# A change to a kernel

A Trainium2 kernel in raw Bass. Each change is traced through the code before it is run; then its result is given, and at the end why.

## The inputs

From the reference program:

~~~python
kernel_name = 'mk_audio_tower_d1_tok_aud1d768_r4_552327'
~~~

The reference program's inputs, by name, type and shape:

~~~text
x: float32 [4, 120000]
L0_tok_cw0: float32 [128, 1, 10]
L0_tok_cb0: float32 [128]
L0_tok_gw0: float32 [128]
L0_tok_gb0: float32 [128]
L0_tok_cw1: float32 [128, 128, 3]
L0_tok_cb1: float32 [128]
L0_tok_gw1: float32 [128]
L0_tok_gb1: float32 [128]
L0_tok_cw2: float32 [128, 128, 3]
L0_tok_cb2: float32 [128]
L0_tok_gw2: float32 [128]
L0_tok_gb2: float32 [128]
L0_tok_cw3: float32 [128, 128, 3]
L0_tok_cb3: float32 [128]
L0_tok_gw3: float32 [128]
L0_tok_gb3: float32 [128]
L0_tok_cw4: float32 [128, 128, 3]
L0_tok_cb4: float32 [128]
L0_tok_gw4: float32 [128]
L0_tok_gb4: float32 [128]
L0_tok_cw5: float32 [128, 128, 2]
L0_tok_cb5: float32 [128]
L0_tok_gw5: float32 [128]
L0_tok_gb5: float32 [128]
L0_tok_pw: float32 [192, 128]
L0_tok_pb: float32 [192]
L0_attn_W_qkv: float32 [192, 576]
L0_attn_W_proj: float32 [192, 192]
L0_attn_b_proj: float32 [192]
L0_attn_proj_mat: float32 [44, 16]
L0_ffn_w_fc: float32 [768, 192]
L0_ffn_b_fc: float32 [768]
L0_ffn_w_proj: float32 [192, 768]
L0_ffn_b_proj: float32 [192]
L0_ffn_alpha_e: float32 [3]
L0_ffn_alpha_r: float32 [3]
~~~

## The kernel

This version passes the check below. Parts that the changes do not touch are left out, as marked.

~~~python
import math
from contextlib import ExitStack
import numpy as np
import concourse.bass as bass
from concourse import mybir
ALU = mybir.AluOpType
ACT = mybir.ActivationFunctionType
AX_X = mybir.AxisListType.X
F32 = mybir.dt.float32
F16 = mybir.dt.float16
I32 = mybir.dt.int32
GELU = ACT.Gelu_apprx_tanh
B = 4
L = 120000
C = 128
P = 125
SP = L // P
K0, S0 = 10, 5
ROWS = [SP // S0 >> n for n in range(6)]
VALID = [P * r - 1 for r in ROWS]
XW = SP + S0
CH = 4
CS = CH * S0
CW = CS + S0
NCH = SP // CS
TK = 4 * CW
UR = 8
UC = UR * P
OC = UC // 2
TAPS = [K0, 3, 3, 3, 3, 2]
EPS = 1e-5
BUFR = UR + 2
PL = BUFR * P
R = ROWS[5]
E = 192
E1 = E - C
HEADS, HD, M = 12, 16, 44
FE = HEADS * M
FA = 8 * M
GR = HEADS // 2
VW = HD + 1
HID = 768
HT = HID // C
HALF = R * P // 2
NORM = 1.0 / math.sqrt(math.sqrt(HD))
RATIO = 1.0 / math.sqrt(M)
FEPS = 1e-4
EMBEDS, RATIOS = (96, 144, 192), (2, 3, 4)
SEG = ((0, 96), (96, 144), (144, 192))
class Slot:
    def __init__(self, stream, layer, batch, j, rows=UR, final=False):
        self.stream, self.layer, self.batch, self.j, self.rows, self.final = stream, layer, batch, j, rows, final
        self.par = j % 2
def plan():
    slots, loops = [], []
    def a(b, j):
        return Slot("A", 1, b, j)
    def layer_b(n, b):
        return [Slot("B", n, b, j) for j in range(ROWS[n - 1] // UR)] + [Slot("B", n, b, ROWS[n - 1] // UR, final=True)]
    def a_end(b):
        return Slot("A", 1, b, ROWS[0] // UR, final=True)
    def loop(body, times):
        first = len(slots)
        for i in range(times):
            slots.extend(body(i))
        size = (len(slots) - first) // times
        if times > 3:
            loops.append((first + size, size, times - 2))
    na = ROWS[0] // UR
    loop(lambda i: [a(0, 2 * i), a(0, 2 * i + 1)], na // 2)
    slots.append(a_end(0))
    for b in range(1, B):
        l2, l3, l4 = (layer_b(n, b - 1) for n in (2, 3, 4))
        loop(lambda i: [a(b, 2 * i), l2[2 * i], a(b, 2 * i + 1), l2[2 * i + 1]], 6)
        slots.extend([l2[12], a(b, 12)])
        loop(lambda i: [l3[2 * i], a(b, 13 + 2 * i), l3[2 * i + 1], a(b, 14 + 2 * i)], 3)
        slots.extend([l3[6], a(b, 19), l4[0], a(b, 20), l4[1], a(b, 21), l4[2], a(b, 22), l4[3], a(b, 23)])
        slots.extend([Slot("B", 5, b - 1, 0), Slot("B", 5, b - 1, 1, rows=4), a_end(b)])
    l2, l3, l4 = (layer_b(n, B - 1) for n in (2, 3, 4))
    loop(lambda i: l2[2 * i:2 * i + 2], 6)
    slots.append(l2[12])
    loop(lambda i: l3[2 * i:2 * i + 2], 3)
    slots.append(l3[6])
    slots.extend(l4)
    slots.extend([Slot("B", 5, B - 1, 0), Slot("B", 5, B - 1, 1, rows=4)])
    return slots, loops
def number(slots):
    g = h = l0 = gn = 0
    last = {}
    finals = {}
    for s, u in enumerate(slots):
        u.c = s
        u.g, u.l0, u.nxt, u.bank = 0, 0, None, s % 2
        if not u.final:
            u.g = g
            u.slot_g = g % 2
            g += 1
        if u.stream == "A" and not u.final:
            u.l0 = l0
            l0 += 1
        u.head = not u.final and u.j == 0
        u.last_of_layer = u.final or (u.layer == 5 and u.j == 1)
        u.size = P if u.final else u.rows * P // 2
    by = {"A": [u for u in slots if u.stream == "A"], "B": [u for u in slots if u.stream == "B"]}
    for st in by.values():
        units = [u for u in st if not u.final]
        for n, u in enumerate(units):
            u.nxt = units[n + 1] if n + 1 < len(units) and units[n + 1].j == u.j + 1 and u.layer != 5 else None
            prev = [v for v in st if v.c < u.c]
            same = [v for v in prev if (not v.final and v.par == u.par)]
            u.buf_free = same[-1].c + 1 if same else 0
            if same:
                for v in prev:
                    if v.final and v.c > same[-1].c and (v.j - 1) % 2 == u.par:
                        u.buf_free = max(u.buf_free, v.c + 1)
            u.all_before = prev[-1].c + 1 if prev else 0
            u.nxt_g = u.nxt.g + 1 if u.nxt is not None else 0
            u.l0_wait = units[n - 2].g + 1 if u.stream == "A" and n >= 2 else 0
    ends = {(u.layer, u.batch): u for u in slots if u.last_of_layer}
    for u in slots:
        u.before, u.after, u.gn, u.tail = [], [], None, 0
    for u in slots:
        if u.last_of_layer:
            u.gn = gn
            gn += 1
        u.need_halo = 0
    lead = slots[:2]
    for u in slots:
        u.coef_need = 1 if u.layer == 1 else ends[(u.layer - 1, u.batch)].gn + 2
        u.n_stats = u.j + 1
    for u in slots:
        if u.final or u in lead:
            continue
        at = u.c - 2
        dep = ends.get((u.layer - 1, u.batch)) if u.layer > 1 else None
        if dep is not None and dep.c >= at:
            slots[dep.c].after.append(u)
        else:
            slots[at].before.append(u)
    issued = len(lead)
    for u in slots:
        issued += len(u.before)
        u.read = issued - 1
        issued += len(u.after)
    for u in slots:
        u.tails = []
    for u in slots:
        if not u.final and u.nxt is not None:
            slots[max(u.c, u.nxt.c - 2)].tails.append(u)
    order = []
    for u in lead:
        order.append(("head", u)) if u.head else None
    for u in slots:
        for v in u.before:
            if v.head and v.layer != 5:
                order.append(("head", v))
        for v in u.tails:
            order.append(("tail", v))
        for v in u.after:
            if v.head and v.layer != 5:
                order.append(("head", v))
    for n, (kind, u) in enumerate(order):
        if kind == "head":
            u.head_copy = n + 1
        else:
            u.tail = n + 1
    for st in by.values():
        units = [u for u in st if not u.final]
        for n, u in enumerate(units):
            u.need_halo = 0
            if u.layer != 5 and u.j == 1:
                u.need_halo = units[n - 1].head_copy
            elif u.layer != 5 and u.j >= 2:
                u.need_halo = units[n - 2].tail
            u.halo_read = 0
            same = [v for v in units[:n] if v.par == u.par]
            if same:
                v = same[-1]
                m = units.index(v)
                reads = []
                if v.head and v.layer != 5:
                    reads.append(v.head_copy)
                if m >= 1 and units[m - 1].nxt is v:
                    reads.append(units[m - 1].tail)
                u.halo_read = max(reads, default=0)
    return lead, gn
def moved(u, i, later):
    v = Slot(u.stream, u.layer, u.batch, u.j + i * (later.j - u.j), u.rows, u.final)
    v.par, v.size, v.head, v.nxt, v.last_of_layer = u.par, u.size, u.head, u.nxt, u.last_of_layer
    v.bank, v.slot_g = u.c % 2, u.g % 2
    v.c = u.c + i * (later.c - u.c)
    v.g = u.g + i * (later.g - u.g)
    v.buf_free = u.buf_free + i * (later.buf_free - u.buf_free)
    v.need_halo = u.need_halo + i * (later.need_halo - u.need_halo)
    v.halo_read = u.halo_read + i * (later.halo_read - u.halo_read)
    v.nxt_g = u.nxt_g + i * (later.nxt_g - u.nxt_g)
    v.l0 = u.l0 + i * (later.l0 - u.l0)
    v.l0_wait = u.l0_wait + i * (later.l0_wait - u.l0_wait)
    v.read = u.read + i * (later.read - u.read)
    v.gn, v.tails = None, [v]
    return v
def take(eng, slots, loops, work):
    s = 0
    spans = {first: (size, times) for first, size, times in loops}
    while s < len(slots):
        if s in spans:
            size, times = spans[s]
            with eng.Fori(0, times) as i:
                for k in range(size):
                    t, later = slots[s + k], slots[s + size + k]
                    work(moved(t, i, later), [moved(x, i, y) for x, y in zip(t.before, later.before)], [])
            s += size * times
        else:
            t = slots[s]
            work(t, t.before, t.after)
            s += 1
def is_zero(n):
    return isinstance(n, int) and n == 0
def is_low(n, least):
    return isinstance(n, int) and n < least
def needs(t, p):
    return not t.final and t.layer == p.layer + 1 and t.batch == p.batch and t.head
def audio_tower(nc, x, w, par, t_in, out):
    slots, loops = plan()
    lead, n_gn = number(slots)
    outer, ctx = ExitStack(), ExitStack()
    h5 = outer.enter_context(nc.sbuf_tensor("h5", [C, B, R * P], F32))
    sb = lambda name, shape, dt=F32: ctx.enter_context(nc.sbuf_tensor(name, shape, dt))
    psum = lambda name, shape, dt=F32: ctx.enter_context(nc.psum_tensor(name, shape, dt))
    sem = lambda name: ctx.enter_context(nc.semaphore(name))
    y = [None] + [sb(f"y{n}", [C, (ROWS[n] + (n < 5)) * P]) for n in range(1, 6)]
    place = [0]
    def early(words):
        place[0] += words
        return y[1][:, place[0] - words:place[0]]
    wn = [early(C * TAPS[n] if n else K0 + 2) for n in range(6)]
    wn[0] = wn[0][:, 0:K0]
    wh = early(C * 3 // 2).bitcast(F16)
    wl = early(C * 3 // 2).bitcast(F16)
# ... lines 240 to 275 left out
    coef0 = sb("coef0", [C, B, 2])
    coef = sb("coef", [C, 6, 2])
    p_l0 = psum("p_l0", [C, 4, 512])
    p_y = psum("p_y", [C, 2, 512])
# ... lines 280 to 291 left out
    l0_done, gelu_done, hi_done, lo_done, halo_done = sem("l0_done"), sem("gelu_done"), sem("hi_done"), sem("lo_done"), sem("halo_done")
    conv_done, evac_done = sem("conv_done"), sem("evac_done")
    gn_stat, gn_group, gn_var, gn_pow, gn_coef = sem("gn_stat"), sem("gn_group"), sem("gn_var"), sem("gn_pow"), sem("gn_coef")
    emb_done = sem("emb_done")
    block = ctx.enter_context(nc.Block())
    def buf(t, parts, ap, off=0):
        row = 1
        for d in t.shape[1:]:
            row *= d
        return bass.AP(t, off, [[row, parts]] + ap)
    def ring_rows(u, plane, row, ap):
        return buf(ring[u.stream], C, ap, off=(u.par * 2 + plane) * PL + row * P)
    def first_row(u):
        return [[P, CH], [CH * P, 2], [1, P]] if u.stream == "A" else [[1, u.rows * P]]
    def split_ap(t, u):
        return buf(t, C, [[2 * P, CH], [P, 2], [1, P]] if u.stream == "A" else [[1, u.rows * P]], off=u.slot_g * UC)
    def y_out(u):
        return y[u.layer][:, bass.ds(u.j * OC, u.size)]
    @block.sync
    def _(sp):
        sp.wait_ge(halo0, 1)
        for b in range(B):
            for p0, p1, n in ((0, 112, XW), (112, P - 1, XW), (P - 1, P, SP)):
                sp.dma_start(xs[p0:p1, b, 0:n], bass.AP(x.tensor, b * L + p0 * SP, [[SP, p1 - p0], [1, n]])).then_inc(loaded_x, 16)
        sp.dma_start(xlast[:, :, :], bass.AP(x.tensor, L - S0, [[0, C], [L, B], [1, S0]])).then_inc(loaded_x, 16)
    @block.gpsimd
    def _(pool):
# ... lines 319 to 336 left out
        def power(n, v):
            pool.wait_ge(gn_var, n)
            pool.tensor_tensor(v, v, mhalf[:, 0:v.shape[1]], ALU.pow).then_inc(gn_pow, 1)
        power(1, gs[:, 0:B])
        for t in slots:
            if t.gn is not None:
                power(t.gn + 2, gs[:, 0:1])
    @block.scalar
    def _(act):
        for n in range(6):
            act.dma_start(wn[n][:, :], w[n]).then_inc(loaded_w[n], 16)
        for n in range(6):
            for k in range(3):
                act.dma_start(pars[:, n, k:k + 1], par[n][k].rearrange("(c o) -> c o", o=1)).then_inc(loaded_p, 16)
        for n in range(6):
            act.wait_ge(w_turned, n + 1)
            if n == 0:
                nc.scalar.copy(w0T16[:, :, :], p_m16[0:TK, 0:CH * C].rearrange("p (i c) -> p i c", i=CH)).then_inc(w_kept, 1)
            else:
                nc.scalar.copy(wT[n][:, :, :, :], p_m16[:, 0:2 * TAPS[n] * C]
                         .rearrange("p (s k c) -> p s k c", s=2, k=TAPS[n])).then_inc(w_kept, 1)
        act.wait_ge(w_turned, 7)
        nc.scalar.copy(w0T[:, :, :], p_m[0:CW, 0:CH * C].rearrange("p (i c) -> p i c", i=CH)).then_inc(w_kept, 1)
        def gelu(u):
            if u.head:
                act.wait_ge(gn_coef, u.coef_need)
            if u.stream == "A":
                act.wait_ge(l0_done, u.l0 + 1)
                src = p_l0[:, 2 * u.par:2 * u.par + 2, 0:2 * CH * P // 2]
                cf = coef0[:, u.batch, :]
                dst = buf(geluf, C, [[UC // 2, 2], [1, UC // 2]], off=u.slot_g * UC)
            else:
                src = y[u.layer - 1][:, bass.ds(u.j * UC + P, u.rows * P)]
                cf = coef[:, u.layer - 1, :]
                dst = geluf[:, u.slot_g, 0:u.rows * P]
            if not is_low(u.g, 2):
                act.wait_ge(hi_done, u.g - 1)
                act.wait_ge(lo_done, u.g - 1)
            nc.scalar.activation(dst, src, GELU, bias=cf[:, 1:2], scale=cf[:, 0:1]).then_inc(gelu_done, 1)
            if not is_zero(u.buf_free):
                act.wait_ge(conv_done, u.buf_free)
            if not is_zero(u.halo_read):
                act.wait_ge(halo_done, u.halo_read)
            act.wait_ge(gelu_done, u.g + 1)
            nc.scalar.copy(ring_rows(u, 0, 2, first_row(u)), split_ap(geluf, u)).then_inc(hi_done, 1)
        for u in lead:
            gelu(u)
        def work(t, before, after):
            for u in before:
                gelu(u)
            act.wait_ge(conv_done, t.c + 1)
            act.wait_ge(gelu_done, t.read)
            if t.layer == 5 and t.head and t.batch:
                act.wait_ge(emb_done, t.batch)
            nc.scalar.copy(y_out(t), p_y[:, t.bank, 0:t.size]).then_inc(evac_done, 1)
            if t.layer == 5 and t.last_of_layer:
                act.wait_ge(gn_coef, t.gn + 2)
                nc.scalar.activation(h5[:, t.batch, :], y[5][:, :], GELU, bias=coef[:, 5, 1:2], scale=coef[:, 5, 0:1]).then_inc(emb_done, 1)
            for u in after:
                gelu(u)
        take(act, slots, loops, work)
    @block.vector
    def _(v):
        chain = [0]
        def link(ins):
            chain[0] += 1
            ins.then_inc(dve, 1)
            v.wait_ge(dve, chain[0])
        v.memset(xs[:, :, SP:XW], 0.0).then_inc(halo0, 1)
        v.memset(ones[:, :], 1.0).then_inc(made_ident, 1)
        v.memset(big[:, :], 0.0)
        v.memset(w0pad[:, :, :], 0.0)
        link(v.memset(w0pad16[:, :, :], 0.0))
        for n in range(6):
            v.wait_ge(loaded_w[n], 16)
            v.tensor_reduce(big[:, n:n + 1], wn[n][:, :], AX_X, ALU.max, apply_absolute_value=True)
        v.wait_ge(loaded_x, 16 * (3 * B + 1))
        link(v.tensor_reduce(big[0:P, 6:6 + B], xs, AX_X, ALU.max, apply_absolute_value=True))
        v.tensor_copy(bigall[:, 0:6], big[:, 0:6]).then_inc(made_big, 1)
        v.wait_ge(made_big, 1)
        v.wait_ge(all_big, 1)
        link(v.tensor_scalar(bigall[:, :], bigall[:, :], 1e-30, None, ALU.max))
        link(v.tensor_scalar(pow2[:, :].bitcast(I32), bigall[:, :].bitcast(I32), 0x7F800000, None, ALU.bitwise_and))
        link(v.reciprocal(inv2[:, :], pow2[:, :]))
        v.tensor_scalar(up[:, 0:6], inv2[:, 0:6], 16.0, None, ALU.mult)
        v.tensor_scalar(up[:, 6:6 + B], inv2[:, 6:6 + B], 64.0, None, ALU.mult)
        v.tensor_scalar(unscale[:, 6:6 + B], pow2[:, 6:6 + B], 1.0 / 64, None, ALU.mult)
        link(v.tensor_scalar(unscale[:, 0:6], pow2[:, 0:6], 1.0 / 16, None, ALU.mult))
        v.tensor_tensor(unscale2[:, :], unscale[:, 0:6], unscale[:, 0:6], ALU.mult)
        link(v.tensor_scalar(unscale[:, 6:6 + B], unscale[:, 6:6 + B], unscale[:, 0:1], None, ALU.mult))
        link(v.tensor_scalar(w0h[:, :], wn[0][:, :], up[:, 0:1], None, ALU.mult))
        link(v.scalar_tensor_tensor(out=w0l[:, :], in0=wn[0][:, :], scalar=up[:, 0:1], in1=w0h[:, :], op0=ALU.mult, op1=ALU.subtract))
        for part, t in ((0, w0h), (1, w0l)):
            for s in range(2):
                v.tensor_copy(buf(w0pad16, C, [[TK + 4 * S0, CH], [4, K0]], off=2 * part + s),
                              buf(t, C, [[0, CH], [1, K0]]))
        v.tensor_copy(buf(w0pad, C, [[CW + S0, CH], [1, K0]]), buf(y[1], C, [[0, CH], [1, K0]])).then_inc(w_split, 1)
# ... lines 434 to 449 left out
        for b in range(B):
            last = v.tensor_tensor_reduce(out=energy[:, b, :], in0=w0pad[:, :, :].rearrange("p i s -> p (i s)"), in1=p_y[:, 0, b * CH * CW:(b + 1) * CH * CW],
                                   scale=1.0, scalar=0.0, op0=ALU.mult, op1=ALU.add, accum_out=acc[:, 0, b:b + 1])
        link(last)
        v.wait_ge(u_done, 2)
        for b in range(B):
            v.tensor_tensor_reduce(out=energy[:, b, :].rearrange("p (i s) -> p i s", i=CH), in0=w0pad[:, :, :],
                                   in1=bass.AP(p_m, b * CW, [[512, C], [0, CH], [1, CW]]),
                                   scale=1.0, scalar=0.0, op0=ALU.mult, op1=ALU.add, accum_out=acc[:, 1, b:b + 1])
            last = v.tensor_tensor_reduce(out=xlast[:, b, :], in0=wn[0][:, 0:S0], in1=xlast[:, b, :],
                                          scale=1.0, scalar=0.0, op0=ALU.mult, op1=ALU.add, accum_out=acc[:, 2, b:b + 1])
        link(last)
        link(v.tensor_tensor(acc[:, 3, :], acc[:, 2, :], acc[:, 2, :], ALU.mult))
# ... lines 463 to 470 left out
        link(v.tensor_tensor(acc[:, 2, :], acc[:, 2, :], acc[:, 2, :], ALU.mult))
        v.tensor_tensor(stat0[:, :, 1], acc[:, 2, :], acc[:, 3, :], ALU.add).then_inc(gn_stat, 1)
        def coefs(n, cnt, layer, group, out_scale, out_bias, un):
            a, t, m = gs[:, 0:cnt], gs[:, 4:4 + cnt], gs[:, 8:8 + 2 * cnt]
            mean, square = m[:, 0:2 * cnt:2], m[:, 1:2 * cnt:2]
            v.wait_ge(gn_group, n)
            link(v.tensor_copy(m, group))
            link(v.tensor_tensor(t, mean, mean, ALU.mult))
            link(v.tensor_tensor(t, square, t, ALU.subtract))
            v.tensor_scalar(a, t, 0.0, EPS, ALU.max, ALU.add).then_inc(gn_var, 1)
            v.wait_ge(gn_pow, n)
            link(v.tensor_scalar(a, a, pars[:, layer, 1:2], None, ALU.mult))
            link(v.tensor_tensor(t, mean, a, ALU.mult))
            link(v.tensor_scalar(t, t, -1.0, pars[:, layer, 2:3], ALU.mult, ALU.add))
            v.tensor_tensor(out_scale, a, un, ALU.mult)
            v.scalar_tensor_tensor(out=out_bias, in0=a, scalar=pars[:, layer, 0:1], in1=t, op0=ALU.mult, op1=ALU.add).then_inc(gn_coef, 1)
            v.wait_ge(gn_coef, n)
        coefs(1, B, 0, p_m[:, 128:128 + 2 * B], coef0[:, :, 0], coef0[:, :, 1], unscale[:, 6:6 + B])
        def keep_chunks(k, b):
            v.wait_ge(t_mm, b * NCH // 2 + k + 1)
            v.tensor_copy(buf(x0T, TK, [[1, 2 * P]], off=(b % 2) * NCH * P + k * 2 * P), p_t[0:TK, 0:2 * P]).then_inc(t_kept, 1)
        with v.Fori(0, NCH // 2) as k:
            keep_chunks(k, 0)
        def low(u):
            v.wait_ge(hi_done, u.g + 1)
            v.wait_ge(gelu_done, u.g + 1)
            nc.vector.tensor_tensor(ring_rows(u, 1, 2, first_row(u)), split_ap(geluf, u),
                                    ring_rows(u, 0, 2, first_row(u)), ALU.subtract).then_inc(lo_done, 1)
            if u.head and u.layer != 5:
                v.wait_ge(lo_done, u.g + 1)
                if u.all_before:
                    v.wait_ge(conv_done, u.all_before)
                src = ring[u.stream]
                nc.vector.tensor_copy(wrap[u.stream][:, :, :], buf(src, C, [[PL, 2], [1, P]], off=u.par * 2 * PL + 2 * P))
                nc.vector.tensor_copy(buf(src, C, [[PL, 2], [1, 2 * P]], off=(1 - u.par) * 2 * PL),
                                      buf(src, C, [[PL, 2], [1, 2 * P]], off=u.par * 2 * PL + UR * P)).then_inc(halo_done, 1)
        for u in lead:
            low(u)
        def work(t, before, after):
            for u in before:
                low(u)
            for m in t.tails:
                v.wait_ge(conv_done, m.c + 1)
                v.wait_ge(lo_done, m.nxt_g)
                src = ring[m.stream]
                nc.vector.tensor_copy(buf(src, C, [[PL, 2], [1, 2 * P]], off=m.par * 2 * PL),
                                      buf(src, C, [[PL, 2], [1, 2 * P]], off=(1 - m.par) * 2 * PL + UR * P)).then_inc(halo_done, 1)
            v.wait_ge(evac_done, t.c + 1)
            skip = P if (t.head and t.layer != 5) else 0
            size = t.size - (1 if t.last_of_layer else 0)
            stats = nc.vector.bn_stats(bst[t.stream][:, bass.ds(t.j * 6, 6)], y[t.layer][:, bass.ds(t.j * OC + skip, size - skip)])
            if t.stream == "A" and not t.final and t.batch + 1 < B:
                keep_chunks(t.j, t.batch + 1)
            if t.gn is not None:
                n = t.layer
                link(stats)
                link(v.bn_aggr(mv[:, :], bst[t.stream][:, 0:6 * (t.n_stats)]))
                link(v.tensor_scalar(gs[:, 0:1], mv[:, 0:1], unscale[:, n:n + 1], pars[:, n, 0:1], ALU.mult, ALU.add))
                link(v.tensor_tensor(gs[:, 4:5], gs[:, 0:1], gs[:, 0:1], ALU.mult))
                v.scalar_tensor_tensor(out=gs[:, 1:2], in0=mv[:, 1:2], scalar=unscale2[:, n:n + 1], in1=gs[:, 4:5],
                                       op0=ALU.mult, op1=ALU.add).then_inc(gn_stat, 1)
                coefs(t.gn + 2, 1, n, p_m[:, 0:2], coef[:, n, 0:1], coef[:, n, 1:2], unscale[:, n:n + 1])
            for u in after:
                low(u)
        take(v, slots, loops, work)
    @block.tensor
    def _(pe):
        pe.wait_ge(made_ident, 3)
        pe.wait_ge(w_split, 1)
        for i in range(CH):
            last = pe.transpose(p_m16[0:TK, i * C:(i + 1) * C], w0pad16[:, i, :], ident16[:, :])
        last.then_inc(w_turned, 1)
        for n in range(1, 6):
            pe.wait_ge(w_split, n + 1)
            pe.wait_ge(w_kept, n)
            for s, t in enumerate((wh, wl)):
                for k in range(TAPS[n]):
                    at = (s * TAPS[n] + k) * C
                    last = pe.transpose(p_m16[:, at:at + C], t[:, k:TAPS[n] * C:TAPS[n]], ident16[:, :])
            last.then_inc(w_turned, 1)
        pe.wait_ge(w_kept, 6)
        for i in range(CH):
            last = pe.transpose(p_m[0:CW, i * C:(i + 1) * C], w0pad[:, i, :], ident[:, :])
        last.then_inc(w_turned, 1)
        pe.wait_ge(x_split, 2 * B)
        for b in range(B):
            for c in range(NCH):
                xc = xs[:, b, c * CS:c * CS + CW]
                last = pe.matmul(p_t[0:CW, b * CW:(b + 1) * CW], xc, xc, start=(c == 0), stop=(c == NCH - 1))
        last.then_inc(g_done, 1)
        pe.wait_ge(g_kept, 1)
        pe.wait_ge(w_kept, 7)
        for b in range(B):
            for i in range(CH):
                at = (b * CH + i) * CW
                last = pe.matmul(p_y[:, 0, at:at + CW], w0T[:, i, :], gram[:, b, :], start=True, stop=True)
        last.then_inc(u_done, 1)
        pe.matmul(p_m[:, 0:B * CW], ones[0:P, :], xsum[:, :, :].rearrange("p b s -> p (b s)"), start=True, stop=True).then_inc(u_done, 1)
# ... lines 569 to 571 left out
        def turn_chunks(k, b):
            n = b * NCH // 2 + k
            pe.wait_ge(t_kept, n) if not is_zero(n) else None
            for c in range(2):
                last = pe.matmul(p_t[0:TK, c * P:(c + 1) * P],
                                 buf(x16, P, [[1, TK]], off=b * 4 * XW + k * (8 * CS) + c * 4 * CS),
                                 ident16[0:P, 0:P], start=True, stop=True)
            last.then_inc(t_mm, 1)
# ... lines 580 to 582 left out
        def first(u):
            pe.wait_ge(t_kept, u.batch * NCH // 2 + u.j + 1)
            if not is_zero(u.l0_wait):
                pe.wait_ge(gelu_done, u.l0_wait)
            for i in range(CH):
                last = pe.matmul(p_l0[:, 2 * u.par + i // 2, (i % 2) * 2 * P:(i % 2 + 1) * 2 * P], w0T16[:, i, :],
                                 buf(x0T, TK, [[1, 2 * P]], off=(u.batch % 2) * NCH * P + u.j * 2 * P), start=True, stop=True)
            last.then_inc(l0_done, 1)
        for u in lead:
            first(u)
        def conv(t):
            n = t.layer
            if not t.final:
                pe.wait_ge(lo_done, t.g + 1)
            if not is_zero(t.need_halo):
                pe.wait_ge(halo_done, t.need_halo)
            if not is_low(t.c, 2):
                pe.wait_ge(evac_done, t.c - 1)
            out = p_y[:, t.bank, 0:t.size]
            if t.final:
                src, q = ring[t.stream], (t.j - 1) % 2
                ops = []
                for k in range(3):
                    for wp, xp in ((0, 0), (0, 1), (1, 0)):
                        if k < 2:
                            rhs, o = buf(src, C, [[1, P]], off=(q * 2 + xp) * PL + (UR + k) * P), p_y[:, t.bank, 0:P]
                        else:
                            rhs, o = wrap[t.stream][:, xp, 1:P], p_y[:, t.bank, 0:P - 1]
                        ops.append((o, wT[n][:, wp, k, :], rhs))
            else:
                half = t.rows // 2
                base = 2 if n == 5 else 0
                ops = [(out, wT[n][:, wp, k, :], ring_rows(t, xp, base + k, [[2 * P, half], [1, P]]))
                       for k in range(TAPS[n]) for wp, xp in ((0, 0), (0, 1), (1, 0))]
            for m, (o, lhs, rhs) in enumerate(ops):
                last = pe.matmul(o, lhs, rhs, start=(m == 0), stop=(m == len(ops) - 1))
            last.then_inc(conv_done, 1)
        def group(t):
            pe.wait_ge(gn_stat, t.gn + 2)
            pe.matmul(p_m[:, 0:2], quad[:, :], gs[:, 0:2], start=True, stop=True).then_inc(gn_group, 1)
        pending = []
        def work(t, before, after):
            for u in before:
                if u.stream == "A":
                    first(u)
            if pending and needs(t, pending[0]):
                group(pending.pop())
            conv(t)
            if t.stream == "A" and not t.final and t.batch + 1 < B:
                turn_chunks(t.j, t.batch + 1)
            if pending:
                group(pending.pop())
            if t.gn is not None:
                pending.append(t)
            for u in after:
                if u.stream == "A":
                    first(u)
        take(pe, slots, loops, work)
        if pending:
            group(pending.pop())
    ctx.close()
    with ExitStack() as ctx:
        transformer(nc, ctx, h5, t_in, out)
    outer.close()
class Tick:
    def __init__(self, sem, per, base=0):
        self.sem, self.per, self.base, self.at = sem, per, base, 0
    def wait(self, eng, b, n):
        eng.wait_ge(self.sem, b * self.per + (self.base + n))
def transformer(nc, ctx, h5, w, out):
    sb = lambda name, shape, dt=F32: ctx.enter_context(nc.sbuf_tensor(name, shape, dt))
    sem = lambda name: ctx.enter_context(nc.semaphore(name))
    bank = ctx.enter_context(nc.psum_tensor("bank", [C, 8, 512], F32))
    pwn = [sb("pwn0", [C, C]), sb("pwn1", [E1, C])]
    pwT = sb("pwT", [C, E])
    wqkv = [sb("wqkv0", [C, 3 * E]), sb("wqkv1", [E1, 3 * E])]
    wpr = [sb("wpr0", [C, E]), sb("wpr1", [E1, E])]
    fcn = sb("fcn", [C, HT, E])
    w0T = [sb("w0Ta", [C, HID]), sb("w0Tb", [E1, HID])]
    w1all = sb("w1all", [C, 2 * HID])
    w1n = [w1all[:, 0:HID], w1all[0:E1, HID:2 * HID]]
    w1T = sb("w1T", [C, HT, E])
    rows = sb("rows", [P, 3, E])
    bfc = sb("bfc", [C, HT])
    alpha = sb("alpha", [C, 6])
    hnum = sb("hnum", [C, HT])
    hnum_i = sb("hnum_i", [C, HT], I32)
    mix = sb("mix", [C, 3, HT])
    tmp = sb("tmp", [C, 3, HT])
    sums = sb("sums", [C, 4])
# ... lines 673 to 704 left out
    zr = sb("zr", [P, 2, HEADS])
    at = sb("at", [P, 2, E])
    atT = [sb("atT0", [C, 2, P]), sb("atT1", [E1, 2, P])]
    osb = fcn[0:P, :, :]
# ... lines 709 to 717 left out
    T = lambda name, per: Tick(sem(name), per)
# ... lines 719 to 727 left out
    def tile_(t, r):
        return t[:, r * P:(r + 1) * P]
    ops = {"pw": (0, 2), "rows": (1, 3), "qkv": (2, 2), "pr": (3, 2), "fc": (4, 1), "w1": (5, 2), "bfc": (6, 1), "alpha": (7, 2), "pm": (8, 1)}
    def loaded(eng, what):
        n, times = ops[what]
        eng.wait_ge(loads[n], 16 * times)
    @block.sync
    def _(sp):
        def load(what, dst, src, slow=False):
            sp.dma_start(dst, src, allow_slow_non_contiguous=slow).then_inc(loads[ops[what][0]], 16)
# ... lines 738 to 740 left out
        for n, name in enumerate(("tok_pb", "attn_b_proj", "ffn_b_proj")):
            load("rows", rows[:, n, :], bass.AP(w[name].tensor, 0, [[0, P], [1, E]]))
        for n in range(2):
            load("qkv", wqkv[n][:, :], w["attn_W_qkv"][n * C:n * C + (C, E1)[n], :])
# ... lines 745 to 760 left out
        def step(ins, n):
            ins.then_inc(made, 1)
            pool.wait_ge(made, n)
# ... lines 764 to 794 left out
    def _(act):
        S = nc.scalar
        def turned(b, mm, kept, banks):
            for half in range(2):
                mm.wait(act, b, half + 1)
                for n, rowsn in enumerate((C, E1)):
                    S.copy(xc[n][:, half * HALF:(half + 1) * HALF], bank[0:rowsn, banks[half][n], 0:HALF]).then_inc(kept.sem, 1)
        def project(b, mm, kept):
            for half in range(2):
                for n, rowsn in enumerate((C, E1)):
                    mm.wait(act, b, 2 * half + n + 1)
                    src = bank[0:rowsn, 2 + 2 * n + half, 0:HALF]
                    S.copy(ft[n][:, half * HALF:(half + 1) * HALF], src).then_inc(kept.sem, 1)
                    S.activation(sq[n][:, half * HALF:(half + 1) * HALF], src, ACT.Square).then_inc(kept.sem, 1)
# ... lines 809 to 813 left out
        with act.Fori(0, B) as b:
            act.wait_ge(iter2, b * 2 + 1)
            project(b, q_mm, q_k)
            for r in range(R):
                S.activation(ek[:, r, :], dk[:, b, r, :], ACT.Exp, bias=kmin[0:P, 0:1]).then_inc(ek_t.sem, 1)
            for s in range(R + 3):
                if s < R:
# ... lines 821 to 823 left out
                if 0 <= s - 1 < R:
# ... lines 825 to 828 left out
                    S.activation(q1T[:, r % 2, 0:4, :], bank[0:2 * M, 4, 0:4 * P].rearrange("p (g t) -> p g t", g=4), ACT.Identity,
                                 bias=feps[0:2 * M, :], scale=RATIO).then_inc(qt_k.sem, 1)
                    S.activation(q1T[:, r % 2, 4:6, :], bank[0:2 * M, 5, 0:2 * P].rearrange("p (g t) -> p g t", g=2), ACT.Identity,
                                 bias=feps[0:2 * M, :], scale=RATIO).then_inc(qt_k.sem, 1)
                if 0 <= s - 3 < R:
                    r = s - 3
# ... lines 835 to 840 left out
            for n in range(2 * HT):
                t, half = n // 2, n % 2
                f_mm.wait(act, b, n + 1)
                S.activation(hid[:, t, half * HALF:(half + 1) * HALF], bank[:, 4 + n % 4, 0:HALF], GELU,
                             bias=bfc[:, t:t + 1]).then_inc(f_k.sem, 1)
    LINKS1, LINKS2 = 3, 22
    @block.vector
    def _(v):
        chain = [0]
        body = [None, 0, 0]
        def link(ins):
            ins.then_inc(ch, 1)
            if body[0] is None:
                chain[0] += 1
                v.wait_ge(ch, chain[0])
            else:
                body[1] += 1
                v.wait_ge(ch, body[0] * body[2] + (chain[0] + body[1]))
# ... lines 859 to 885 left out
        link(v.tensor_scalar(sums[:, 2:3], alpha[:, 2:3], sums[:, 3:4], None, ALU.mult))
        loaded(v, "rows")
        loaded(v, "bfc")
        loaded(v, "fc")
        for s, (e0, e1) in enumerate(SEG):
            v.tensor_scalar(rows[:, 2, e0:e1], rows[:, 2, e0:e1], sums[0:P, s:s + 1], None, ALU.mult)
            last = v.tensor_tensor(fcn[:, :, e0:e1], fcn[:, :, e0:e1], bass.AP(mix, s * HT, [[3 * HT, C], [1, HT], [0, e1 - e0]]), ALU.mult)
        last.then_inc(twk, 1)
# ... lines 894 to 921 left out
        def wide(k, n0, n):
            return bass.AP(k[0], k[1] + n0, [[2 * HEADS, P], [1, n], [0, M]])
        body[2] = LINKS1
        with v.Fori(0, B) as b:
            body[0], body[1] = b, 0
            v.tensor_copy(hcur[:, :], h5[:, b, :]).then_inc(hc.sem, 1)
            for r in range(R):
                h_mm.wait(v, b, r + 1)
                last = v.tensor_tensor(res[:, b, r, :], bank[0:P, r, 0:E], rows[:, 0, :], ALU.add)
            link(last)
            normed(b, lambda r: res[:, b, r, :], var_t, pow_t, xn_t)
            vb = (6, 7, 0, 1, 2, 3)
            for r in range(R):
# ... lines 935 to 941 left out
            for r in range(R):
                a, c = pairs[r % 3]
                dk_mm.wait(v, b, r + 1)
                pn = P - 1 if r == R - 1 else P
                v.tensor_reduce(kmax[0:pn, b, 2 * r:2 * r + 1], bank[0:pn, a, 0:FA], AX_X, ALU.max)
                v.tensor_reduce(kmax[0:pn, b, 2 * r + 1:2 * r + 2], bank[0:pn, c, 0:FE - FA], AX_X, ALU.max)
# ... lines 948 to 967 left out
        with v.Fori(0, B) as b:
# ... lines 969 to 974 left out
            for s in range(R + 4):
# ... lines 976 to 987 left out
                if 0 <= s - 2 < R:
# ... lines 989 to 993 left out
                    link(v.reciprocal(zr[:, r % 2, :], o[:, :, HD]))
                    v.tensor_tensor(at[:, r % 2, :].rearrange("p (h d) -> p h d", d=HD), o[:, :, 0:HD],
                                    bass.AP(zr, r % 2 * HEADS, [[2 * HEADS, P], [1, HEADS], [0, HD]]), ALU.mult).then_inc(at_t.sem, 1)
                if 0 <= s - 4 < R:
                    r = s - 4
                    pr_mm.wait(v, b, r + 1)
                    v.tensor_tensor(xn[:, r, :], bank[0:P, 7, 256:256 + E], rows[:, 1, :], ALU.add).then_inc(pr_k.sem, 1)
                    pr_k.wait(v, b, r + 1)
                    last = v.tensor_tensor(res[:, b, r, :], res[:, b, r, :], xn[:, r, :], ALU.add)
            link(last)
            normed(b, lambda r: res[:, b, r, :], var2, pow2, x2_t)
            for r in range(R):
                y_mm.wait(v, b, r + 1)
                last = v.tensor_tensor(xn[:, r, :], bank[0:P, r, 0:E], rows[:, 2, :], ALU.add)
            link(last)
            v.wait_ge(stored.sem, b * 32 + 32)
# ... lines 1010 to 1016 left out
    def _(pe):
# ... lines 1018 to 1040 left out
        def mm(out, pairs, inc=None):
            for n, (lhs, rhs) in enumerate(pairs):
                last = pe.matmul(out, lhs, rhs, start=(n == 0), stop=(n == len(pairs) - 1))
            if inc:
                last.then_inc(inc.sem, 1)
        def turn(b, need, done, banks):
            for r in range(R):
                need.wait(pe, b, r + 1)
                half, k = r // 3, r % 3
                pe.transpose(bank[0:C, banks[half][0], k * P:(k + 1) * P], xn[:, r, 0:C], ident[0:P, 0:P])
                last = pe.transpose(bank[0:E1, banks[half][1], k * P:(k + 1) * P], xn[:, r, C:E], ident[0:P, 0:P])
                if k == 2:
                    last.then_inc(done.sem, 1)
        def project(src, col, done):
            for half in range(2):
                for n, rn in enumerate((C, E1)):
                    c0 = col + n * C
                    mm(bank[:, 2 + 2 * n + half, 0:HALF],
                       [(wqkv[k][:, c0:c0 + C], src(k, half)) for k in range(2)], done)
        def features(r, a, c, done):
            mm(bank[0:P, a, 0:FA], [(tile_(ft[0], r), feat[0][:, :, :].rearrange("p h m -> p (h m)"))])
            mm(bank[0:P, a, FA:FA + HEADS], [(tile_(sq[n], r), diag[n][:, :]) for n in range(2)])
            mm(bank[0:P, c, 0:FE - FA], [(tile_(ft[1], r), feat[1][:, :, :].rearrange("p h m -> p (h m)"))], done)
        with pe.Fori(0, B) as b:
# ... lines 1065 to 1068 left out
            xt_k.wait(pe, b, 4)
            project(lambda k, half: xc[k][:, half * HALF:(half + 1) * HALF], E, k_mm)
            for r, a in enumerate((6, 7, 0, 1, 2, 3)):
                if r == 4:
# ... lines 1073 to 1080 left out
        with pe.Fori(0, B) as b:
            pe.wait_ge(iter2, b * 2 + 1)
            project(lambda k, half: xt[k][:, b, half * HALF:(half + 1) * HALF], 0, q_mm)
            q_k.wait(pe, b, 8)
            k1_t.wait(pe, b, R)
            for g in range(GR):
                for r in range(R):
                    pn = P - 1 if r == R - 1 else P
                    last = pe.matmul(bank[0:2 * M, 6, g * 2 * VW:(g + 1) * 2 * VW], ek[0:pn, r, g * 2 * M:(g + 1) * 2 * M],
                                     bass.AP(vals, b * (R * HEADS * VW) + (r * HEADS + 2 * g) * VW, [[B * R * HEADS * VW, pn], [1, 2 * VW]]),
                                     start=(r == 0), stop=(r == R - 1))
            last.then_inc(kv_mm.sem, 1)
            for s in range(R + 4):
# ... lines 1094 to 1116 left out
                if 0 <= s - 3 < R:
                    r = s - 3
                    at_t.wait(pe, b, r + 1)
                    if r >= 1:
                        at_k.wait(pe, b, 2 * r)
                    pe.transpose(bank[0:C, 6, 0:P], at[:, r % 2, 0:C], ident[0:P, 0:P])
                    pe.transpose(bank[0:E1, 6, 128:128 + P], at[:, r % 2, C:E], ident[0:P, 0:P]).then_inc(at_mm.sem, 1)
                if 0 <= s - 4 < R:
                    r = s - 4
# ... lines 1126 to 1140 left out
_CONV = [f"L0_tok_{k}{n}" for n in range(6) for k in ("cw", "cb", "gw", "gb")]
_REST = ["tok_pw", "tok_pb", "attn_W_qkv", "attn_W_proj", "attn_b_proj", "attn_proj_mat", "ffn_w_fc", "ffn_b_fc",
         "ffn_w_proj", "ffn_b_proj", "ffn_alpha_e", "ffn_alpha_r"]
def kernel(**inputs):
# ... lines 1145 to 1150 left out
    for name in ["x"] + _CONV + ["L0_" + n for n in _REST]:
# ... lines 1152 to 1155 left out
        args[name] = nc.dram_tensor(f"in_{name}", a.shape, _mybir.dt.from_np(a.dtype), kind="ExternalInput").ap()
    out = nc.dram_tensor("out", (B, R * P - 1, E), _mybir.dt.float32, kind="ExternalOutput").ap()
# ... lines 1158 to 1163 left out
~~~

## The check

Each version is built for the chip and then run in the instruction-level simulator with its race detector on. The run must end, and the outputs must be finite and agree with the reference within bounds. A version can fail by a data race, a semaphore race, a deadlock, NaN or inf, wrong values, a read of memory that it has not written, or a refusal by the build. The simulator fills memory that was never written with NaN and refuses most reads of bytes that still belong to an earlier tile.

## Change 1, to the kernel above

~~~diff
--- before.py
+++ after.py
@@ -71,11 +71,12 @@
     slots.append(a_end(0))
     for b in range(1, B):
         l2, l3, l4 = (layer_b(n, b - 1) for n in (2, 3, 4))
-        loop(lambda i: [a(b, 2 * i), l2[2 * i], a(b, 2 * i + 1), l2[2 * i + 1]], 6)
-        slots.extend([l2[12], a(b, 12)])
-        loop(lambda i: [l3[2 * i], a(b, 13 + 2 * i), l3[2 * i + 1], a(b, 14 + 2 * i)], 3)
-        slots.extend([l3[6], a(b, 19), l4[0], a(b, 20), l4[1], a(b, 21), l4[2], a(b, 22), l4[3], a(b, 23)])
-        slots.extend([Slot("B", 5, b - 1, 0), Slot("B", 5, b - 1, 1, rows=4), a_end(b)])
+        slots.extend([a(b, 0), a(b, 1), a(b, 2)])
+        loop(lambda i: [l2[4 * i], l2[4 * i + 1], a(b, 3 + 2 * i), l2[4 * i + 2], l2[4 * i + 3], a(b, 4 + 2 * i)], 3)
+        slots.extend([l2[12], a(b, 9), a(b, 10), a(b, 11)])
+        loop(lambda i: [l3[2 * i], l3[2 * i + 1], a(b, 12 + i)], 3)
+        slots.extend([l3[6], a(b, 15), a(b, 16), a(b, 17), l4[0], a(b, 18), l4[1], l4[2], a(b, 19)])
+        slots.extend([l4[3], a(b, 20), a(b, 21), a(b, 22), Slot("B", 5, b - 1, 0), a(b, 23), Slot("B", 5, b - 1, 1, rows=4), a_end(b)])
     l2, l3, l4 = (layer_b(n, B - 1) for n in (2, 3, 4))
     loop(lambda i: l2[2 * i:2 * i + 2], 6)
     slots.append(l2[12])
@@ -507,6 +508,8 @@
         for u in lead:
             low(u)
         def work(t, before, after):
+            if t.stream == "A" and not t.final and t.batch + 1 < B:
+                keep_chunks(t.j, t.batch + 1)
             for u in before:
                 low(u)
             for m in t.tails:
@@ -519,8 +522,6 @@
             skip = P if (t.head and t.layer != 5) else 0
             size = t.size - (1 if t.last_of_layer else 0)
             stats = nc.vector.bn_stats(bst[t.stream][:, bass.ds(t.j * 6, 6)], y[t.layer][:, bass.ds(t.j * OC + skip, size - skip)])
-            if t.stream == "A" and not t.final and t.batch + 1 < B:
-                keep_chunks(t.j, t.batch + 1)
             if t.gn is not None:
                 n = t.layer
                 link(stats)
@@ -627,9 +628,9 @@
                     first(u)
             if pending and needs(t, pending[0]):
                 group(pending.pop())
-            conv(t)
             if t.stream == "A" and not t.final and t.batch + 1 < B:
                 turn_chunks(t.j, t.batch + 1)
+            conv(t)
             if pending:
                 group(pending.pop())
             if t.gn is not None:
~~~

### Trace

1. Hunk by hunk.
- `plan()`: reorders the slots for b = 1..3. `a(b,0), a(b,1), a(b,2)` now come before `l2[0]`, and the inner loops have 3 trips. It changes every derived count (`c`, `g`, `read`, `buf_free`, halo numbers) and the order of accesses to `y[1]`, the rings and `geluf`.
- Vector `work`: `keep_chunks` moves to the front (`t_mm`, `t_kept`, `p_t`, `x0T`).
- Tensor `work`: `turn_chunks` moves ahead of `conv(t)`.

2. Coverage. ROWS = 192, 96, 48, 24, 12, 6. Stream A has 24 units: 3 + 6 (j = 3..8) + 3 (9..11) + 3 (12..14) + 15..17, 18, 19, 20..22, 23. Layer 2 uses indices 0..11 and the final 12, layer 3 uses 0..5 and 6, layer 4 uses 0..2 and 3. Every slot appears once.

3. Loops. `if times > 3` excludes three trips, so the new loops are unrolled. `moved` applies only to the untouched 12-trip loop of batch 0 and the 6-trip loop of batch 3, so no new body needs to be affine.

4. Can the moved chunk calls block each other? In slot t, PE runs `first(before)`, then `turn_chunks(t.j, b+1)`, which waits `t_kept` for the previous chunk. Vector kept that chunk at the previous A slot. Vector then waits `t_mm` for this chunk, and PE reaches it without needing Vector's slot t. A queued `group` needs `gn_stat` from the final's slot, which Vector issues earlier. While Vector waits on `gn_group` inside the final's slot, PE needs from Vector for slot t+1 only lows, tails and chunk keeps issued by slot t-1; where slot t+1 is the head that needs those coefficients, PE runs `group` before its `conv`. No cycle appears.

5. Is `p_t` or `x0T` overwritten early? `turn_chunks` n waits `t_kept` ≥ n. A keep for batch b+1 lands in the half of batch b-1, whose `first` matmuls precede the `turn_chunks` matmul. The Trainium skill says matmuls complete in program order, and the keep waits that matmul's `t_mm`. Closed.

6. Who shares `y[1]`? It is [C, 97*125], with no batch axis. `a(b,j)` evacuates to `y[1][500j : 500j+500]`, while `l2[k]` of batch b-1 reads `bass.ds(u.j * UC + P, ...)`, which is [1000k+125, 1000k+1125). So `a(b,0)`, writing 0..499, must follow the gelu of `l2[0]`, which reads 125..1124.

7. Old order: `a_end(b-1)` at s-1, `a(b,0)` at s, `l2[0]` at s+1. For `l2[0]`, `at` = s-1 and `dep.c` = s-1, so it goes to `after` of `a_end`. ACT issued its gelu before evacuating s, and `act.wait_ge(gelu_done, t.read)` waited for it. Safe.

8. New order: `a(b,0)` at s, `a1` at s+1, `a2` at s+2, `l2[0]` at s+3. Now `at` = s+1 and `dep.c` = s-1 < at, so `l2[0]` is in `before` of slot s+1. ACT in slot s issues `gelu(a2)`, then the copy into `y[1][:, 0:500]` for batch b. Only in slot s+1 does it issue the gelu of `l2[0]`. Columns 125..499 of batch b-1 are already being replaced. `t.read` counts only gelus issued so far, so it gives no protection.

9. Does any wait order that copy with the later read? `gelu(l2[0])` waits `gn_coef` for `a_end(b-1)`, whose coefficients depend on evacuations through s-1 only. With g(a0) = G, `l2[0]` has g = G+3, so `hi_done` and `lo_done` ≥ G+2 cover units through `a1`, whose work precedes the copy of slot s. ACT never waits `evac_done`. Nothing it meets before the read implies that the copy at s has finished. The Trainium skill measured a stale same-engine result on ScalarE when an accumulator output fed the next op's scale, so queue order alone is not completion. The kernel itself puts `act.wait_ge(gelu_done, u.g + 1)` between its activation and the dependent copy.

10. Remaining overlaps. `a1` (500..999) evacuates after the gelu of `l2[0]` in the same slot. `a2` (1000..1499) at s+2 follows the gelu of `l2[1]`, issued in `before` of s+2. `a3` at s+5 needs `l2[1]`, already read. Layers 3, 4 and 5 stay within stream B; their finals stand four slots before the next head, so those gelus fall in `before`. Only `a(b,0)` is misplaced.

11. Weighing. At b = 1, in every schedule, the ACT copy of `a(1,0)` and the ACT read for `l2[0]` of batch 0 share `y[1]` columns 125..499 with no semaphore between them. The race detector should meet this unordered pair first. If same-queue order were accepted, layer 2 would take batch 1's values and the result would be finite but wrong. The forecast is a data race, with wrong values as the runner-up.

Verdict before the run: it fails with a data race (chance of passing: 4 in 100).

### Result

The version failed with a data race.

~~~text
RaceCondition: Single-core race (core 0)
READ(y1) without proper synchronization with prior op WRITE(y1) which is Activation instruction #111, but this READ is only synchronized with Activation instructions through #109.
Prior Instruction I-288 : ACT TensorCopy wait:S[gelu_done]>=26 out=[dt.float32@y1_set:[[12125, 128], [1, 500]]] in=[dt.float32@p_y_set+512:[[1024, 128], [1, 500]]]  update:S[evac_done]++1
Current Instruction I-292 : ACT Activation wait:S[lo_done]>=26 out=[dt.float32@geluf_set+1000:[[2000, 128], [1, 1000]]] in=[dt.float32@y1_set+125:[[12125, 128], [1, 1000]], dt.float32@coef_set+3:[[12, 128], [1, 1]], dt.float32@coef_set+2:[[12, 128], [1, 1]], 0] func=ActivationFunctionType.Gelu_apprx_tanh  update:S[gelu_done]++1
~~~

## Trying a fix

Step 8 found it: I-288 is the copy of `a(1, 0)`, I-292 the gelu of `l2[0]`, reading `y1` from column 125; its `lo_done` 26 is 27 - 1. Moving `l2[0]` to s+2 issues that gelu before the copy; later A slots shift.

~~~diff
--- before.py
+++ after.py
@@ -72,7 +72,7 @@
     for b in range(1, B):
         l2, l3, l4 = (layer_b(n, b - 1) for n in (2, 3, 4))
-        slots.extend([a(b, 0), a(b, 1), a(b, 2)])
-        loop(lambda i: [l2[4 * i], l2[4 * i + 1], a(b, 3 + 2 * i), l2[4 * i + 2], l2[4 * i + 3], a(b, 4 + 2 * i)], 3)
-        slots.extend([l2[12], a(b, 9), a(b, 10), a(b, 11)])
+        slots.extend([a(b, 0), a(b, 1)])
+        loop(lambda i: [l2[4 * i], l2[4 * i + 1], a(b, 2 + 2 * i), l2[4 * i + 2], l2[4 * i + 3], a(b, 3 + 2 * i)], 3)
+        slots.extend([l2[12], a(b, 8), a(b, 9), a(b, 10), a(b, 11)])
         loop(lambda i: [l3[2 * i], l3[2 * i + 1], a(b, 12 + i)], 3)
         slots.extend([l3[6], a(b, 15), a(b, 16), a(b, 17), l4[0], a(b, 18), l4[1], l4[2], a(b, 19)])
~~~

With `l2[0]` at s+2, its gelu is in `before` of slot s, and ACT waits its `gelu_done` before the copy. `l2[1]` is read at s+1, before `a(b, 2)` writes at s+4. All 24 A units remain. The gelu waits for a coefficient whose group PE issues after `conv` of slot s, which needs nothing from that gelu. A hidden fault in the moved chunk calls is the remaining risk. Chance of passing: 88 in 100.

The patched version passed the check.

The pass confirms that reading `l2[0]` before the copy of `a(b, 0)` removes the race, and that the moved chunk calls do not deadlock in this order; the patched version was not run on a chip. It cures the fault. It gives up `a(b, 2)` ahead of `l2[0]`, and four A units now follow `l2[12]`. By the code, the head `a(b, 0), l2[0], a(b, 1), a(b, 2)` would serve the fault too; it was not run. No hunk was tested alone.

## Why change 1 failed

The deciding rule comes from the code: `y[1]` has no batch axis, so batch b-1 must be read before batch b overwrites it. Before the change, `l2[0]` fell into `after` of `a_end`, and `act.wait_ge(gelu_done, u.g + 1)` finished its gelu ahead of the copy. A chip would be harmed: an `evac_done` wait alone would order the pair but feed batch 1's values to layer 2. That variant was not run.

The trace in hindsight. The forecast was right, and steps 8 and 9 decided it; both hold. Step 10's claim that `a1` evacuates after the gelu of `l2[0]` holds because of `act.wait_ge(gelu_done, u.g + 1)` (28 for `l2[0]`), which it did not quote; `t.read` at slot 26 is only 27. Its "four slots" holds for the changed plans of b = 1..3, not for the unchanged tail of batch 3; in the patched version `l3[0]` stands five slots after `l2[12]`. The first run stopped at the race. The patched version ran to the end, which bears out step 4 for its own order. The wrong-value runner-up was not reached.

To carry over. When a slot order is changed and a buffer has no batch axis, list for each new overwrite the last read of the old batch and the slot in which that read is actually issued, and the wait that finishes it before the write. A look-ahead placement rule can move the read behind the write.
